# A change to a kernel

A Trainium2 kernel in raw Bass. Each change is traced through the code before it is run; then its result is given, and at the end why.

## The inputs

From the reference program:

~~~python
kernel_name = 'mk_recurrent_d1_jaxref_r8_9545c3'
~~~

The reference program's inputs, by name, type and shape:

~~~text
L0_attn_qkv: float32 [2, 1024, 256]
L0_attn_in_proj: float32 [768, 256]
L0_attn_in_proj_bias: float32 [768]
L0_attn_out_w: float32 [256, 256]
L0_attn_out_b: float32 [256]
L0_attn_alibi_slopes: float32 [16]
L0_ffn_w_norm: float32 [256]
L0_ffn_w_router: float32 [256, 32]
L0_ffn_w_gate: float32 [32, 256, 176]
L0_ffn_w_up: float32 [32, 256, 176]
L0_ffn_w_down: float32 [32, 176, 256]
L0_ffn_sw_gate: float32 [256, 704]
L0_ffn_sw_up: float32 [256, 704]
L0_ffn_sw_down: float32 [704, 256]
L0_ffn_w_shared_gate: float32 [256, 1]
~~~

## The kernel

This version passes the check below. Parts that the changes do not touch are left out, as marked.

~~~python
from contextlib import ExitStack
import concourse.bass as bass
from concourse import mybir
F32 = mybir.dt.float32
BF16 = mybir.dt.bfloat16
I32 = mybir.dt.int32
U32 = mybir.dt.uint32
ALU = mybir.AluOpType
ACT = mybir.ActivationFunctionType
AX_X = mybir.AxisListType.X
P = 128
B, S, D = 2, 1024, 256
T = B * S
NT = T // P
NQ = S // P
KC = D // P
H = 16
DH = D // H
E, TOPK, F, CAP = 32, 4, 176, 128
# ... lines 20 to 23 left out
SCALE = float(DH) ** -0.5
# ... lines 25 to 29 left out
UNITS = B * H
SLOTS = 4
SPLIT_ROWS = 6 * DH
SHIFT = SPLIT_ROWS
ROWS = SHIFT + 3 + 12
BLK = 256
O_BANK, AUX = 5, 6
# ... lines 37 to 43 stand in the diff
AHEAD = 2 * NQ
P1_BANK = [0, 2, 0, 2, 0, 1, 0, 2]
P2_BANK = [4, 4, 4, 4, 3, 3, 3, 3]
def prob_offset(s):
    return s * (s + 1) // 2 * P
def build(nc, x, in_proj, in_b, out_w, out_b, slopes, w_norm, w_router, w_gate, w_up, w_down,
          sw_gate, sw_up, sw_down, w_sg, out):
    ctx = ExitStack()
    with ctx:
        def sb(name, shape, dt=F32):
            return ctx.enter_context(nc.sbuf_tensor(name, shape, dt))
        def sem(name):
            return ctx.enter_context(nc.semaphore(name))
        def dram(name, shape, dt=F32):
            return nc.dram_tensor(name, shape, dt, kind="Internal").ap()
        xf_rows = dram("xf_rows", (T, D))
        moe_rows = dram("moe_rows", (T + CAP, D))
        slot_table = dram("slot_table", (CAP * E, 4), I32)
        q_parts = dram("q_parts", (3, B * D, S), BF16)
        k_parts = dram("k_parts", (3, B * D, S), BF16)
        q_alibi = dram("q_alibi", (UNITS, 15, S), BF16)
        k_alibi = dram("k_alibi", (UNITS, 15, S), BF16)
        att_rows = dram("att_rows", (B * D, S))
        XN = sb("XN", [P, NT, D])
        STACKS = sb("STACKS", [P, 2 * SLOTS, S], BF16)
        stf = STACKS[:, :, :].rearrange("p a s -> p (a s)").bitcast(F32)
        XF = stf.rearrange("p (t d) -> p t d", d=D)
        XNT = sb("XNT", [P, KC, T])
        XFT = sb("XFT", [P, KC, T])
        SH = XNT[:, :, :].rearrange("p a (t d) -> p (a t) d", d=D)
        ATTS = stf.rearrange("p (b a s) -> p b a s", b=B, a=KC)
        VS = sb("VS", [P, UNITS, NQ * DH])
        PB = sb("PB", [P, 2, 36 * P])
        pbf = PB[:, :, :].rearrange("p a n -> p (a n)")
        OH = pbf[:, 0:2048].rearrange("p (t k e) -> p t k e", t=NT, k=TOPK)
        PROD = pbf[:, 2048:4096].rearrange("p (t k e) -> p t k e", t=NT, k=TOPK)
        X = pbf[:, 0:T * D // P].rearrange("p (t d) -> p t d", d=D)
        INW = pbf[:, 0:1536].rearrange("p (a d) -> p a d", a=6)
        OW = pbf[:, 2048:2560].rearrange("p (a d) -> p a d", a=2)
        QV = [pbf[:, 4096 + 512 * r:4096 + 512 * (r + 1)] for r in range(3)]
        SPL = [pbf[:, 5632 + 768 * r:5632 + 768 * (r + 1)].bitcast(BF16).rearrange("p (a t) -> p a t", a=3)
# ... lines 85 to 87 left out
        WG = [sb(f"WG{r}", [P, KC, F]) for r in range(SLOTS)]
        WU = [sb(f"WU{r}", [P, KC, F]) for r in range(SLOTS)]
        WD = [sb(f"WD{r}", [FE, 2, D]) for r in range(SLOTS)]
        SWG = sb("SWG", [P, KC, FS])
        SWU = sb("SWU", [P, KC, FS])
        SWD = sb("SWD", [P, NF, D])
        WIT = sb("WIT", [P, KC, 3 * D + PAD])
        OWT = sb("OWT", [P, KC, D])
# ... lines 96 to 102 stand in the diff
        CNT = sb("CNT", [1, B, NQ])
        IDF = sb("IDF", [P, P])
        IDB = sb("IDB", [P, P], BF16)
# ... lines 106 to 113 left out
        vsb = VS[0:H, :, :].rearrange("p u n -> p (u n)").bitcast(BF16).rearrange("p (a s) -> p a s", s=S)
# ... lines 115 to 160 left out
        IDX = sb("IDX", [P, SLOTS, 4], I32)
# ... lines 162 to 166 left out
        XFB = sb("XFB", [P, KC, BLK])
        SGB = sb("SGB", [P, 2])
        PSB = ctx.enter_context(nc.psum_tensor("PSB", [P, 8, 512], F32))
        psf = PSB[:, :, :].rearrange("p a n -> p (a n)")
# ... lines 171 to 173 left out
        row_loaded = sem("row_loaded")
# ... lines 175 to 180 left out
        xn_ready = sem("xn_ready")
        xf_ready = sem("xf_ready")
        stat_ready = sem("stat_ready")
        ss_ready = sem("ss_ready")
        sqrt_ready = sem("sqrt_ready")
# ... lines 186 to 191 stand in the diff
        slope_rows_ready = sem("slope_rows_ready")
        int_rows_ready = sem("int_rows_ready")
# ... lines 194 to 225 left out
        shared_out = sem("shared_out")
# ... lines 227 to 230 left out
        scale_ready = sem("scale_ready")
        idx_ready = sem("idx_ready")
        xe_loaded = [sem(f"xe_loaded{r}") for r in range(2)]
        xet_ready = sem("xet_ready")
# ... lines 235 to 245 stand in the diff
            return PSB[:, n % 8, :]
        class Link:
            def __init__(self, eng, semaphore):
                self.eng, self.semaphore, self.n = eng, semaphore, 0
            def __call__(self, ins):
                self.n += 1
                ins.then_inc(self.semaphore, 1)
                self.eng.wait_ge(self.semaphore, self.n)
# ... lines 254 to 256 left out
        def unit(it, k, per=1, add=0):
            return it * (SLOTS * per) + (per * k + add)
        def turn(it, k, n, per=1, add=0):
            return it * (SLOTS // n * per) + (per * (k // n) + add)
# ... lines 261 to 269 left out
        def aux_done(it, k, task):
# ... lines 271 to 274 left out
            if task == DN:
                return ye_ready, unit(it, k, 1, 1)
            if task != GU and k % SLOTS == 3:
                return shared_out, turn(it, k, SLOTS, 2, 1 if task == SA else 2)
            return silu_done, silu(it, k, task) + 1
        def phases(eng, phase):
            phase(0, 0, True, True)
            phase(0, 1, False, True)
            with eng.Fori(0, UNITS // SLOTS - 1) as it:
                for k in range(2, SLOTS + 2):
                    phase(it, k, False, True)
            phase(UNITS // SLOTS - 1, 2, False, False)
            phase(UNITS // SLOTS - 1, 3, False, False)
        def is_last(it, k):
            return isinstance(it, int) and unit(it, k) == UNITS - 1
        block = ctx.enter_context(nc.Block())
        @block.sync
        def _(sp):
            x_t = x.rearrange("b (t p) d -> p (b t) d", p=P)
            for g in range(4):
                sp.dma_start(XN[:, 4 * g:4 * g + 4, :], x_t[:, 4 * g:4 * g + 4, :]).then_inc(x_loaded[g], 16)
            sp.dma_start(INW, in_proj.rearrange("(a p) d -> p a d", p=P)).then_inc(w_loaded, 16)
            sp.dma_start(OW, out_w.rearrange("(a p) d -> p a d", p=P)).then_inc(w_loaded, 16)
            sp.dma_start(SL[:, :], slopes.rearrange("(h a) -> h a", a=1)).then_inc(slope_loaded, 16)
# ... lines 299 to 306 stand in the diff
            sp.dma_start(SWG[:, :, :], sw_gate.rearrange("(a p) f -> p a f", p=P)).then_inc(sw_loaded, 16)
            sp.dma_start(SWU[:, :, :], sw_up.rearrange("(a p) f -> p a f", p=P)).then_inc(sw_loaded, 16)
# ... lines 309 to 316 left out
            for b in range(B):
                qa = q_alibi[b * H:(b + 1) * H, 3:15].rearrange("h (p r) s -> h p r s", r=4)
                ka = k_alibi[b * H:(b + 1) * H, 3:15].rearrange("h (p r) s -> h p r s", r=4)
                for dst, r, src in ((qa, 0, None), (qa, 2, None), (ka, 1, None), (ka, 3, None),
                                    (ka, 0, 0), (ka, 2, 1), (qa, 1, 2), (qa, 3, 3)):
                    source = SROW if src is None else \
                        IROW[:, src:src + 1, :].broadcast_to([H, 3, S])
                    sp.dma_start(dst[:, :, r, :], source).then_inc(alibi_stored, 16)
                sp.dma_start(k_alibi[b * H:(b + 1) * H, 0:3], ONER.unsqueeze(1).broadcast_to([H, 3, S]))\
                    .then_inc(alibi_stored, 16)
                sp.dma_start(q_alibi[b * H:(b + 1) * H, 0:3], ZROW.unsqueeze(1).broadcast_to([H, 3, S]))\
                    .then_inc(alibi_stored, 16)
            sp.wait_ge(xn_ready, NT)
            sp.dma_start(moe_rows[0:T].rearrange("(t p) d -> p t d", p=P), XN[:, :, :]).then_inc(moe_started, 16)
# ... lines 331 to 350 stand in the diff
                    if dst is QS:
                        plan = ((0, 0), (1, 1), (2, 2), (3, 0), (4, 1), (5, 0))
                    else:
                        plan = ((0, 0), (1, 0), (2, 0), (3, 1), (4, 1), (5, 2))
                    for r, part in plan:
                        sp.dma_start(t[r * DH:(r + 1) * DH, :], one[part]).then_inc(stack_loaded[slot], 16)
                sp.dma_start(QS[slot][SHIFT:ROWS, :], q_alibi[bass.ds(u, 1)].rearrange("a r s -> (a r) s"))\
# ... lines 358 to 376 stand in the diff
                rows = att_rows[bass.ds(unit(it, k, DH), DH), :].rearrange("d (t q) -> d t q", q=P)
                for c in range(4):
                    sp.dma_start(rows[:, c:NQ - c:NQ - 1 - 2 * c, :], OEV[32 * c:32 * c + DH, k % SLOTS, :, :])\
# ... lines 380 to 386 stand in the diff
            for k in range(SLOTS):
# ... lines 388 to 398 stand in the diff
                sp.dma_start(out_t[:, 2 * g:2 * g + 2, :], X[:, 2 * g:2 * g + 2, :]).then_inc(stored, 16)
            sp.wait_ge(stored, 16 * (NT // 2))
        @block.tensor
        def _(pe):
            def begin(n):
                if n >= 8:
                    pe.wait_ge(pro_free[n % 8], n // 8)
# ... lines 406 to 408 left out
            for m in range(4):
                o = begin(W0 + m)
                for a in range(2):
                    for c in range(KC):
# ... lines 413 to 419 stand in the diff
                    for a in range(2):
                        for c in range(KC):
# ... lines 422 to 431 stand in the diff
                for a in range(8):
                    t = 8 * g + a
                    for c in range(KC):
# ... lines 435 to 441 stand in the diff
                    n = (QK0 if b == 0 else QK1) + j
                    tg, m = 2 * b + j // 4, j % 4
                    o = begin(n)
                    for c in range(KC):
                        ins = pe.matmul(o, WIT[:, c, m * P:(m + 1) * P], XNT[:, c, tg * 512:(tg + 1) * 512],
                                        start=(c == 0), stop=(c == KC - 1))
                    ins.then_inc(pro_ready[n % 8], 1)
            qk(0)
            o = begin(POS0)
            pe.wait_ge(onehot_ready, 1)
            pe.matmul(o, LT[:, :], MB[:, :, :].rearrange("p t e -> p (t e)"), start=True, stop=False)
            pe.matmul(o, ONEB[:, :], MC[:, :, :].rearrange("p t e -> p (t e)"), start=False, stop=True)\
                .then_inc(pro_ready[POS0 % 8], 1)
            qk(1)
            for g in range(8):
                o = begin(V0 + g)
                for a in range(2):
                    t = 2 * g + a
                    for c in range(KC):
                        ins = pe.matmul(o[:, a * D:(a + 1) * D], XNT[:, c, t * P:(t + 1) * P],
                                        WIT[:, c, 2 * D:3 * D], start=(c == 0), stop=(c == KC - 1))
                ins.then_inc(pro_ready[(V0 + g) % 8], 1)
            o = begin(U0)
            pe.wait_ge(tsum_ready, 1)
            pe.wait_ge(row_loaded, 80)
# ... lines 467 to 477 left out
            ins.then_inc(pro_ready[U0 % 8], 1)
            for b in range(8):
                pe.wait_ge(pro_free[b], PRO_TASKS // 8)
            def pass1(it, k, s):
                i = step_tile(s)
                slot = k % SLOTS
                base = P1_BANK[s] * 512
# ... lines 485 to 499 left out
            def pass2(it, k, s, ahead):
                j = step_tile(s)
                slot = k % SLOTS
                base = P2_BANK[s] * 512
# ... lines 504 to 548 left out
            def c_transpose(o, ready, parts_count):
# ... lines 550 to 553 left out
                ins.then_inc(ready, 1)
            def expert_transpose(it, k, o, ready):
# ... lines 556 to 558 left out
                ins.then_inc(ready, 1)
            def expert_up(it, k, o, ready):
# ... lines 561 to 569 left out
                ins.then_inc(ready, 1)
            def expert_down(it, k, o, ready):
# ... lines 572 to 575 left out
                ins.then_inc(ready, 1)
            def shared(it, k, task, part, last):
                slot, which = k % SLOTS, 0 if task == SA else 1
                b, _ = aux(it, k, aux_index(task, last))
                o, ready = PSB[:, AUX + b, :], aux_ready[b]
# ... lines 581 to 598 left out
                if part:
                    ins.then_inc(ready, 1)
# ... lines 601 to 625 left out
                    if s == 6 and not last:
                        c_transpose(*aux_begin(it, k, C), unit(it, k, 1, 2))
            phases(pe, phase)
# ... lines 629 to 644 stand in the diff
            def task(n):
                act.wait_ge(pro_ready[n % 8], n // 8 + 1)
                return bank(n)
            def evacuate(n, dst, src):
                act.activation(dst, src, ACT.Copy).then_inc(pro_free[n % 8], 1)
            act.wait_ge(stat_ready, 1)
            act.activation(NRM[:, 1, :], NRM[:, 0, :], ACT.Sqrt).then_inc(sqrt_ready, 1)
            for m in range(3):
                n = W0 + m
                evacuate(n, WIT[:, :, 2 * m * P:(2 * m + 2) * P].rearrange("p c (a m) -> p a c m", a=2),
                         task(n).rearrange("p (a c m) -> p a c m", a=2, c=KC))
            evacuate(W0 + 3, OWT[:, :, :].rearrange("p c (a m) -> p a c m", a=2),
                     task(W0 + 3).rearrange("p (a c m) -> p a c m", a=2, c=KC))
            for t in range(NT):
                act.wait_ge(xn_ready, t + 1)
                if t >= 2:
                    act.wait_ge(ss_ready, t - 1)
                act.activation(SQJ[:, t % 2, :], XN[:, t, :], ACT.Square, accum_out=SS[:, t:t + 1])\
                    .then_inc(ss_ready, 1)
# ... lines 664 to 692 stand in the diff
                .then_inc(pro_free[U0 % 8], 1)
            def exp1(it, k, s):
                i, par = step_tile(s), k % 2
                base = P1_BANK[s] * 512
                sc = psf[:, base:base + (i + 1) * P]
# ... lines 698 to 700 left out
                act.activation(sc, sc, ACT.Exp, bias=NEGM[:, par, i:i + 1],
                               accum_out=LSUM[:, par, i:i + 1]).then_inc(exp1_done, 1)
            def exp2(it, k, s):
                base = P2_BANK[s] * 512
# ... lines 705 to 707 left out
                act.activation(PB[:, k % 2, prob_offset(s):prob_offset(s) + (s + 1) * P],
                               psf[:, base:base + (s + 1) * P], ACT.Exp).then_inc(exp2_done, 1)
# ... lines 710 to 723 left out
            def shared(it, k, a, task_):
# ... lines 725 to 728 left out
                else:
# ... lines 730 to 732 left out
                    dst = SH[:, t, :] if isinstance(t, int) else SH[:, bass.ds(t, 1), :].rearrange("p o d -> p (o d)")
                    act.activation(dst, o[:, 0:D], ACT.Copy, scale=SGB[:, which:which + 1]).then_inc(shared_out, 1)
# ... lines 735 to 739 left out
            def weigh(it, k, last):
# ... lines 741 to 744 left out
                act.activation(YE[:, k % 2, :], o[:, 0:D], ACT.Copy,
                               scale=IDX[:, k % SLOTS, 1:2].bitcast(F32)).then_inc(ye_ready, 1)
# ... lines 747 to 770 left out
            for g in range(NT // 2):
                act.wait_ge(fin_z, g + 1)
                e = XFT[:, :, :].rearrange("p c n -> p (c n)")[:, 512 * g:512 * (g + 1)]
                act.activation(e, XN[:, 2 * g:2 * g + 2, :].rearrange("p a d -> p (a d)"), ACT.Tanh, scale=0.5).then_inc(fin_e, 1)
        @block.vector
        def _(dve):
# ... lines 777 to 797 left out
            dve.tensor_scalar(NRM[:, 0, :], MV[:, :, 1], LN_EPS, None, ALU.add).then_inc(stat_ready, 1)
# ... lines 799 to 812 left out
            for t in range(NT):
                dve.tensor_scalar(XN[:, t, :], XN[:, t, :], MV[:, t, 0:1], NRM[:, 5, t:t + 1],
                                  ALU.subtract, ALU.mult).then_inc(xn_ready, 1)
            dve.wait_ge(row_loaded, 80)
# ... lines 817 to 819 left out
            dve.tensor_scalar(NR2[:, 0, :], SS[:, :], 1.0 / D, RMS_EPS, ALU.mult, ALU.add).then_inc(stat_ready, 1)
            dve.wait_ge(stat_ready, 2)
            root(NR2, 2)
            dve.wait_ge(xn_ready, NT)
            for t in range(NT):
                dve.scalar_tensor_tensor(out=XF[:, t, :], in0=XN[:, t, :], scalar=NR2[:, 5, t:t + 1],
                                         in1=WN[:, :], op0=ALU.mult, op1=ALU.mult).then_inc(xf_ready, 1)
            for n in (R0, R0 + 1):
                dve.wait_ge(pro_free[n % 8], n // 8 + 1)
# ... lines 829 to 832 left out
            link(dve.tensor_tensor(LS0[:, :, :], LG[:, :, 0:E], V8[:, :, 0:1].broadcast_to([P, NT, E]), ALU.subtract))
            link(dve.tensor_tensor(W4[:, :, :], V8[:, :, 0:TOPK], V8[:, :, 0:1].broadcast_to([P, NT, TOPK]),
                                   ALU.subtract))
# ... lines 836 to 846 left out
            for n in range(W0, W0 + 4):
                dve.wait_ge(pro_free[n % 8], 1)
            link(dve.tensor_tensor(OH, IO32[:, :].unsqueeze(1).unsqueeze(1).broadcast_to([P, NT, TOPK, E]),
                                   IDXF[:, :, :].unsqueeze(3).broadcast_to([P, NT, TOPK, E]), ALU.is_equal))
            link(dve.tensor_tensor(PROD[:, :, 0:2, :], OH[:, :, 0:2, :], OH[:, :, 2:4, :], ALU.add))
            link(dve.tensor_tensor(MB[:, :, :], PROD[:, :, 0, :], PROD[:, :, 1, :], ALU.add))
            link(dve.memset(MC[:, 0, :], 0.0))
            for t in range(1, NT):
                ins = dve.tensor_tensor(MC[:, t, :], MC[:, t - 1, :], MB[:, t - 1, :], ALU.add)
# ... lines 856 to 872 stand in the diff
            dve.wait_ge(token_ids, 3)
            link(dve.tensor_tensor(RWS[:, :, :, 1].bitcast(F32), W4E[:, :, :],
                                   ZR[:, :].unsqueeze(2).broadcast_to([P, NT, TOPK]), ALU.mult))
            link(dve.tensor_scalar(SG[:, :], SGE[:, :], 0.5, 0.5, ALU.mult, ALU.add))
            pos = bank(POS0).rearrange("p (t e) -> p t e", e=E)
            dve.wait_ge(pro_ready[POS0 % 8], POS0 // 8 + 1)
            dve.tensor_tensor(PROD, OH, pos.unsqueeze(2).broadcast_to([P, NT, TOPK, E]), ALU.mult)\
                .then_inc(pro_free[POS0 % 8], 1)
            dve.wait_ge(pro_free[POS0 % 8], POS0 // 8 + 1)
            link(dve.tensor_reduce(PK[:, :, :], PROD, AX_X, ALU.add))
            link(dve.tensor_scalar(BAD[:, :, :], PK[:, :, :], float(CAP), float(CAP * E), ALU.is_ge, ALU.mult))
            link(dve.scalar_tensor_tensor(out=DST[:, :, :], in0=PK[:, :, :], scalar=float(E), in1=IDXF[:, :, :],
                                          op0=ALU.mult, op1=ALU.add))
            link(dve.tensor_tensor(DST2[:, :, :], DST[:, :, :], BAD[:, :, :], ALU.add))
            dve.tensor_copy(DI[:, :, :], DST2[:, :, :].rearrange("p t k -> p k t")).then_inc(dest_ready, 1)
            qk_split(0)
            for n in range(XN0, XN0 + 8):
                dve.wait_ge(pro_free[n % 8], n // 8 + 1)
            link(dve.tensor_reduce(TS[:, :, :], XNT[:, :, :].rearrange("p c (t q) -> p c t q", q=P), AX_X, ALU.add))
            ts = TS[:, :, :].rearrange("p c (b t) -> p c b t", b=B)
            link(dve.memset(XS[:, :, :, NQ - 1], 0.0))
            for t in reversed(range(NQ - 1)):
# ... lines 895 to 900 stand in the diff
                dve.wait_ge(pro_ready[n % 8], n // 8 + 1)
                for a in range(2):
                    t = 2 * g + a
                    b = t // NQ
                    ins = dve.tensor_tensor(VS[:, b * H:(b + 1) * H, DH * (t % NQ):DH * (t % NQ + 1)],
                                            bank(n)[:, a * D:(a + 1) * D].rearrange("p (h d) -> p h d", d=DH),
                                            BV[:, :].rearrange("p (h d) -> p h d", d=DH), ALU.add)
                    if a == 0:
                        link(ins)
                ins.then_inc(pro_free[n % 8], 1)
            def row_max(it, k, s):
                i, par = step_tile(s), k % 2
                base = P1_BANK[s] * 512
# ... lines 914 to 916 left out
                dve.tensor_reduce(NEGM[:, par, i:i + 1], psf[:, base:base + (i + 1) * P], AX_X, ALU.max,
# ... lines 918 to 926 left out
            def silu_up(it, k, a, task_, dst, rows):
# ... lines 928 to 934 left out
                dve.scalar_tensor_tensor(out=RT[0:rows, :], in0=ET[0:rows, z % 2, :], scalar=1.0,
                                         in1=psum[:, 0:BLK], op0=ALU.add, op1=ALU.mult).then_inc(silu_chain, 1)
                dve.wait_ge(silu_chain, n + 1)
                dve.scalar_tensor_tensor(out=dst, in0=RT[0:rows, :], scalar=0.5, in1=psum[:, BLK:2 * BLK],
                                         op0=ALU.mult, op1=ALU.mult).then_inc(silu_done, 1)
# ... lines 940 to 948 left out
            def evacuate_heads(it, k):
# ... lines 950 to 954 left out
                dve.tensor_tensor(OEV[:, slot, :, :], PSB[:, O_BANK, 0:2 * P].rearrange("p (t q) -> p t q", q=P),
                                  ul.unsqueeze(2).broadcast_to([P, 2, P]), ALU.add).then_inc(o_evacuated, 1)
# ... lines 957 to 960 left out
            dve.wait_ge(pro_free[U0 % 8], U0 // 8 + 1)
            def phase(it, k, first, ahead):
                last = is_last(it, k)
                ix = lambda t: aux_index(t, last)
                for s in range(NQ):
# ... lines 966 to 979 left out
                            dve.wait_ge(aux_ready[b], before + 1)
                        silu_up(it, k, ix(GU), GU, HE[:, :, :].rearrange("p f c -> p (f c)"), FE)
# ... lines 982 to 1014 stand in the diff
            link(pool.memset(IDF[:, :], 0.0))
            link(pool.memset(IDB[:, :], 0.0))
            link(pool.memset(MQ[:, :], 0.0))
# ... lines 1018 to 1023 stand in the diff
            pool.affine_select(out=IDB[:, :], in_=IDB[:, :], compare_op=ALU.not_equal, fill=1.0, base=0,
                               pattern=[[-1, P]], channel_multiplier=1).then_inc(mask_ready, 1)
            pool.affine_select(out=MQ[:, :], in_=MQ[:, :], compare_op=ALU.is_ge, fill=MASK, base=0,
                               pattern=[[-1, P]], channel_multiplier=1).then_inc(mask_ready, 1)
            pool.affine_select(out=MK[:, :], in_=MK[:, :], compare_op=ALU.is_ge, fill=MASK, base=0,
                               pattern=[[1, P]], channel_multiplier=-1).then_inc(mask_ready, 1)
            pool.affine_select(out=LT[:, :], in_=LT[:, :], compare_op=ALU.is_gt, fill=0.0, base=0,
                               pattern=[[1, P]], channel_multiplier=-1).then_inc(mask_ready, 1)
            pool.memset(ONER, 1.0).then_inc(alibi_ready, 1)
            for r, pattern in enumerate(([[P, NQ], [0, P]], [[0, NQ], [1, P]], [[-P, NQ], [0, P]],
                                         [[0, NQ], [-1, P]])):
                pool.iota(IROW[:, r, :].rearrange("p (t q) -> p t q", q=P), pattern, base=0, channel_multiplier=0,
# ... lines 1036 to 1038 left out
            pool.iota(IO32[:, :], [[1, E]], base=0, channel_multiplier=0,
                      allow_small_or_imprecise_dtypes=True).then_inc(const_ready, 1)
            link(pool.iota(CNT[:, :, :], [[0, B], [-P, NQ]], base=P * (NQ - 1), channel_multiplier=0,
                           allow_small_or_imprecise_dtypes=True))
            pool.tensor_scalar(CNT[:, :, :], CNT[:, :, :], FLOOR, None, ALU.mult).then_inc(const_ready, 1)
            pool.memset(VH[:, :, :, :], 0.0).then_inc(const_ready, 1)
            link(pool.memset(TI[:, :, :], 0))
            pool.iota(TI[:, :, 2], [[0, E]], base=T, channel_multiplier=1).then_inc(table_tile, 1)
            link(pool.memset(RWS[:, :, :, 3], 0))
            pool.iota(RWS[:, :, :, 0], [[P, NT], [0, TOPK]], base=0, channel_multiplier=1).then_inc(token_ids, 1)
            pool.iota(RWS[:, :, :, 2], [[P, NT], [0, TOPK]], base=0, channel_multiplier=1).then_inc(token_ids, 1)
            pool.memset(RWS[:, :, :, 1], 0).then_inc(token_ids, 1)
            def chain(it, k):
# ... lines 1052 to 1061 left out
                pool.tensor_tensor(cc, NEGM[:, par, :], LNS[:, :], ALU.add).then_inc(c_chain, 1)
                hold(pool, seed_exp, n + 1)
                pool.tensor_tensor(t, lsum, LEX[:, :], ALU.mult).then_inc(c_chain, 1)
                hold(pool, c_chain, unit(it, k, 11, 2))
                pool.tensor_scalar(t, t, -1.0, None, ALU.add).then_inc(c_chain, 1)
                hold(pool, c_chain, unit(it, k, 11, 3))
                pool.tensor_scalar(a, t, -1 / 3, 0.5, ALU.mult, ALU.add).then_inc(c_chain, 1)
                hold(pool, c_chain, unit(it, k, 11, 4))
                pool.tensor_tensor(a, a, t, ALU.mult).then_inc(c_chain, 1)
                hold(pool, c_chain, unit(it, k, 11, 5))
                pool.tensor_scalar(a, a, -1.0, None, ALU.add).then_inc(c_chain, 1)
                hold(pool, c_chain, unit(it, k, 11, 6))
                pool.tensor_tensor(a, a, t, ALU.mult).then_inc(c_chain, 1)
                hold(pool, c_chain, unit(it, k, 11, 7))
                pool.tensor_tensor(cc, cc, a, ALU.add).then_inc(c_chain, 1)
# ... lines 1077 to 1079 left out
                pool.tensor_tensor(t, cc, C3[:, :, 0], ALU.subtract).then_inc(c_chain, 1)
# ... lines 1081 to 1083 left out
                pool.tensor_tensor(C3[:, :, 2], t, C3[:, :, 1], ALU.subtract).then_inc(c_parts_ready, 1)
# ... lines 1085 to 1098 left out
            for n in range(V0, V0 + 8):
                pool.wait_ge(pro_free[n % 8], n // 8 + 1)
            def sbuf_cols(tile, start, n):
                return tile[:, start:start + n] if isinstance(start, int) else tile[:, bass.ds(start, n)]
            def prepare(it, k):
# ... lines 1104 to 1107 left out
                pool.tensor_copy(VH[:, par, :, 0:DH],
                                 sbuf_cols(vflat, unit(it, k, NQ * DH), NQ * DH)
                                 .rearrange("p (t d) -> p t d", d=DH)).then_inc(v_ready, 1)
# ... lines 1111 to 1114 left out
                pool.indirect_dma_start(
                    out=XE[:, par, :], out_offset=None, in_=xf_rows,
                    in_offset=bass.IndirectOffsetOnAxis(ap=IDX[:, slot, 0:1].bitcast(U32), axis=0),
                    bounds_check=T - 1, oob_is_err=False).then_inc(xe_loaded[par], 16)
# ... lines 1119 to 1126 left out
            def scatter(it, k):
# ... lines 1128 to 1132 left out
                pool.indirect_dma_start(
                    out=moe_rows, out_offset=bass.IndirectOffsetOnAxis(ap=IDX[:, slot, 2:3].bitcast(U32), axis=0),
                    in_=YE[:, par, :], in_offset=None, bounds_check=T + CAP - 1, oob_is_err=True,
                    compute_op=ALU.add).then_inc(moe_added, 16)
            prepare(0, 0)
            copy_block(0, 0)
            def phase(it, k, first, ahead):
# ... lines 1140 to 1148 left out
                if k % SLOTS == SLOTS - 1 and not last:
                    b, before = aux(it, k - 1, SB)
                    hold(pool, aux_ready[b], before + 1)
# ... lines 1152 to 1157 stand in the diff
def kernel(**inputs):
    import numpy as _np
    import concourse.bacc as _bacc
# ... lines 1161 to 1168 left out
    args.append(nc.dram_tensor("out_0_dram", (B, S, D), _mybir.dt.float32, kind="ExternalOutput").ap())
# ... lines 1170 to 1172 left out
~~~

## The check

Each version is built for the chip and then run in the instruction-level simulator with its race detector on. The run must end, and the outputs must be finite and agree with the reference within bounds. A version can fail by a data race, a semaphore race, a deadlock, NaN or inf, wrong values, a read of memory that it has not written, or a refusal by the build. The simulator fills memory that was never written with NaN and refuses most reads of bytes that still belong to an earlier tile.

## Change 1, to the kernel above

~~~diff
--- before.py
+++ after.py
@@ -37,7 +37,7 @@
 PAD = 16
 TR, SA, GU, SB, C, DN = range(6)
 AUX_TASKS = 6
-W0, XN0, XF0, R0, QK0, POS0, QK1, V0, U0 = 0, 4, 12, 20, 22, 30, 31, 39, 47
+W0, XF0, R0, XN0, QK0, POS0, QK1, V0, U0 = 0, 4, 12, 14, 22, 30, 31, 39, 47
 PRO_TASKS = 48
 def step_tile(s):
     return NQ - 1 - s
@@ -96,7 +96,8 @@
         RW = sb("RW", [P, KC, E + 1])
         WN = sb("WN", [P, D])
         BV = sb("BV", [P, D])
-        OB = sb("OB", [P, D])
+        OBR = sb("OBR", [1, D])
+        ONEF = sb("ONEF", [1, P])
         BQK = sb("BQK", [P, 4])
         BQS = sb("BQS", [P, 4])
         BVR = sb("BVR", [1, D + PAD])
@@ -186,6 +187,8 @@
         pro_ready = [sem(f"pro_ready{b}") for b in range(8)]
         pro_free = [sem(f"pro_free{b}") for b in range(8)]
         qv_ready = sem("qv_ready")
+        rest_ready = sem("rest_ready")
+        second_ready = sem("second_ready")
         split_ready = sem("split_ready")
         split_stored = [sem(f"split_stored{r}") for r in range(3)]
         alibi_ready = sem("alibi_ready")
@@ -235,11 +238,14 @@
         ye_ready = sem("ye_ready")
         moe_added = sem("moe_added")
         ye_free = sem("ye_free")
-        fin_loaded = sem("fin_loaded")
+        att_loaded = sem("att_loaded")
+        x_again = sem("x_again")
+        moe_loaded = [sem(f"moe_loaded{g}") for g in range(NT // 2)]
+        fin_gate = sem("fin_gate")
+        fin_product = sem("fin_product")
         fin_mm = sem("fin_mm")
         fin_z = sem("fin_z")
         fin_e = sem("fin_e")
-        fin_chain = sem("fin_chain")
         fin_out = sem("fin_out")
         stored = sem("stored")
         def bank(n):
@@ -299,8 +305,9 @@
             sp.dma_start(RW[:, :, 0:E], w_router.rearrange("(a p) e -> p a e", p=P)).then_inc(rw_loaded, 16)
             sp.dma_start(RW[:, :, E:E + 1], w_sg.rearrange("(a p) e -> p a e", p=P),
                          allow_slow_non_contiguous=True).then_inc(rw_loaded, 16)
-            for tile, row in ((WN, w_norm), (BV, in_b[2 * D:3 * D]), (OB, out_b)):
+            for tile, row in ((WN, w_norm), (BV, in_b[2 * D:3 * D])):
                 sp.dma_start(tile[:, :], row.partition_broadcast(P)).then_inc(row_loaded, 16)
+            sp.dma_start(OBR[:, :], out_b.rearrange("(a d) -> a d", a=1)).then_inc(row_loaded, 16)
             sp.dma_start(BVR[:, 0:D], in_b[2 * D:3 * D].rearrange("(a d) -> a d", a=1)).then_inc(row_loaded, 16)
             sp.dma_start(BQK[:, :], in_b[0:2 * D].rearrange("(m p) -> p m", p=P),
                          allow_slow_non_contiguous=True).then_inc(row_loaded, 16)
@@ -331,20 +338,20 @@
             sp.dma_start(moe_rows[T:T + CAP], XN[:, 0, :]).then_inc(moe_started, 16)
             sp.wait_ge(xf_ready, NT)
             sp.dma_start(xf_rows.rearrange("(t p) d -> p t d", p=P), XF).then_inc(xf_stored, 16)
-            for n in range(16):
+            def store_parts(n):
                 b, tg, m = n // 8, n // 4 % 2, n % 4
                 parts = (q_parts if m < 2 else k_parts)
                 r0 = b * D + m % 2 * P
                 sp.wait_ge(split_ready, n + 1)
                 sp.dma_start(parts[:, r0:r0 + P, tg * 512:(tg + 1) * 512].rearrange("a p t -> p a t"), SPL[n % 3])\
                     .then_inc(split_stored[n % 3], 16)
-            for r in range(3):
-                sp.wait_ge(split_stored[r], 16 * len(range(r, 16, 3)))
+            for n in range(8):
+                store_parts(n)
             sp.wait_ge(alibi_stored, 16 * 10 * B)
             sp.wait_ge(xf_stored, 16)
             for n in range(XF0, XF0 + 8):
                 sp.wait_ge(pro_free[n % 8], n // 8 + 1)
-            def load_unit(u_head, u, slot):
+            def load_stack(u_head, u, slot):
                 for dst, rows in ((QS, q_parts), (KS, k_parts)):
                     one = (rows[:, bass.ds(u_head, DH), :])
                     t = dst[slot]
@@ -358,19 +365,33 @@
                     .then_inc(stack_loaded[slot], 16)
                 sp.dma_start(KS[slot][SHIFT:ROWS, :], k_alibi[bass.ds(u, 1)].rearrange("a r s -> (a r) s"))\
                     .then_inc(stack_loaded[slot], 16)
+            def load_expert(u, slot):
                 sp.dma_start(WG[slot][:, :, :], w_gate[bass.ds(u, 1)].rearrange("o (a p) f -> p (o a) f", p=P))\
                     .then_inc(expert_loaded[slot], 16)
                 sp.dma_start(WU[slot][:, :, :], w_up[bass.ds(u, 1)].rearrange("o (a p) f -> p (o a) f", p=P))\
                     .then_inc(expert_loaded[slot], 16)
                 sp.dma_start(WD[slot][:, :, :], w_down[bass.ds(u, 1)].rearrange("o (a p) d -> p (o a) d", p=FE))\
                     .then_inc(expert_loaded[slot], 16)
-            for u in range(3):
-                load_unit(u * DH, u, u)
+            for r in range(3):
+                sp.wait_ge(split_stored[r], 16 * len(range(r, 8, 3)))
+            load_stack(0, 0, 0)
+            for n in range(8, 10):
+                store_parts(n)
+            load_stack(DH, 1, 1)
+            for n in range(10, 16):
+                store_parts(n)
+            for u in (2, 3):
+                load_stack(u * DH, u, u)
+            for u in range(4):
+                load_expert(u, u)
+            for r in range(3):
+                sp.wait_ge(split_stored[r], 16 * len(range(r, 16, 3)))
             def phase(it, k):
                 hold(sp, p2_ready, unit(it, k, NQ))
                 bank_, before = aux(it, k - 1, DN)
                 hold(sp, aux_ready[bank_], before + 1)
-                load_unit(unit(it, k, DH, 3 * DH), unit(it, k, 1, 3), (k + 3) % SLOTS)
+                load_stack(unit(it, k, DH, 3 * DH), unit(it, k, 1, 3), (k + 3) % SLOTS)
+                load_expert(unit(it, k, 1, 3), (k + 3) % SLOTS)
                 store_heads(it, k - 1)
             def store_heads(it, k):
                 hold(sp, o_evacuated, unit(it, k, 1, 1))
@@ -380,7 +401,6 @@
                         .then_inc(o_stored[k % SLOTS], 16)
             for r in range(SLOTS):
                 sp.sem_inc(o_stored[r], 64)
-            load_unit(3 * DH, 3, 3)
             with sp.Fori(0, UNITS // SLOTS - 1) as it:
                 for k in range(1, SLOTS + 1):
                     phase(it, k)
@@ -388,11 +408,13 @@
                 store_heads(UNITS // SLOTS - 1, k)
             for r in range(SLOTS):
                 sp.wait_ge(o_stored[r], 64 * (UNITS // SLOTS + 1))
-            sp.dma_start(ATTS, att_rows.rearrange("(b a p) t -> p b a t", b=B, p=P)).then_inc(fin_loaded, 16)
+            sp.dma_start(ATTS, att_rows.rearrange("(b a p) t -> p b a t", b=B, p=P)).then_inc(att_loaded, 16)
             sp.wait_ge(pv_done, UNITS * NQ)
-            sp.dma_start(X, x_t).then_inc(fin_loaded, 16)
+            sp.dma_start(X, x_t).then_inc(x_again, 16)
             sp.wait_ge(moe_added, 16 * UNITS)
-            sp.dma_start(XN[:, :, :], moe_rows[0:T].rearrange("(t p) d -> p t d", p=P)).then_inc(fin_loaded, 16)
+            moe_t = moe_rows[0:T].rearrange("(t p) d -> p t d", p=P)
+            for g in range(NT // 2):
+                sp.dma_start(XN[:, 2 * g:2 * g + 2, :], moe_t[:, 2 * g:2 * g + 2, :]).then_inc(moe_loaded[g], 16)
             out_t = out.rearrange("b (t p) d -> p (b t) d", p=P)
             for g in range(NT // 2):
                 sp.wait_ge(fin_out, g + 1)
@@ -413,7 +435,7 @@
                         src = INW[:, 2 * m + a, c * P:(c + 1) * P] if m < 3 else OW[:, a, c * P:(c + 1) * P]
                         ins = pe.transpose(o[:, (2 * a + c) * P:(2 * a + c + 1) * P], src, IDF[:, :])
                 ins.then_inc(pro_ready[(W0 + m) % 8], 1)
-            for base, src_t, ready in ((XN0, XN, xn_ready), (XF0, XF, xf_ready)):
+            def transpose_rows(base, src_t, ready):
                 for g in range(8):
                     o = begin(base + g)
                     pe.wait_ge(ready, 2 * g + 2)
@@ -422,10 +444,10 @@
                             ins = pe.transpose(o[:, (2 * a + c) * P:(2 * a + c + 1) * P],
                                                src_t[:, 2 * g + a, c * P:(c + 1) * P], IDF[:, :])
                     ins.then_inc(pro_ready[(base + g) % 8], 1)
+            transpose_rows(XF0, XF, xf_ready)
             pe.wait_ge(rw_loaded, 32)
             for g in range(2):
                 o = begin(R0 + g)
-                pe.wait_ge(pro_free[(XF0 + 4 * g + 3) % 8], (XF0 + 4 * g + 3) // 8 + 1)
                 for q in range(4):
                     n = XF0 + 4 * g + q
                     pe.wait_ge(pro_free[n % 8], n // 8 + 1)
@@ -435,7 +457,8 @@
                         ins = pe.matmul(o[:, 64 * a:64 * a + E + 1], XFT[:, c, t * P:(t + 1) * P], RW[:, c, :],
                                         start=(c == 0), stop=(c == KC - 1))
                 ins.then_inc(pro_ready[(R0 + g) % 8], 1)
-            for n in range(W0, XF0):
+            transpose_rows(XN0, XN, xn_ready)
+            for n in (*range(W0, W0 + 4), *range(XN0, XN0 + 8)):
                 pe.wait_ge(pro_free[n % 8], n // 8 + 1)
             def qk(b):
                 for j in range(8):
@@ -629,16 +652,20 @@
             values(UNITS // SLOTS - 1, SLOTS - 1, 6)
             values(UNITS // SLOTS - 1, SLOTS - 1, 7)
             expert_down(UNITS // SLOTS - 1, SLOTS - 1, *aux_begin(UNITS // SLOTS - 1, SLOTS - 1, DN, True))
-            pe.wait_ge(fin_loaded, 48)
+            pe.wait_ge(att_loaded, 16)
             pe.wait_ge(o_evacuated, UNITS)
             pe.wait_ge(exp2_done, UNITS * NQ)
             for g in range(NT // 2):
+                if g == AUX:
+                    pe.wait_ge(ye_ready, UNITS)
+                    pe.wait_ge(shared_out, 2 * (UNITS // SLOTS))
                 for a in range(2):
                     t = 2 * g + a
                     b, tb = t // NQ, t % NQ
                     for c in range(KC):
                         ins = pe.matmul(PSB[:, g, a * D:(a + 1) * D], ATTS[:, b, c, tb * P:(tb + 1) * P],
-                                        OWT[:, c, :], start=(c == 0), stop=(c == KC - 1))
+                                        OWT[:, c, :], start=(c == 0), stop=False)
+                    ins = pe.matmul(PSB[:, g, a * D:(a + 1) * D], ONEF[:, :], OBR[:, :], start=False, stop=True)
                 ins.then_inc(fin_mm, 1)
         @block.scalar
         def _(act):
@@ -664,29 +691,40 @@
             act.wait_ge(stat_ready, 2)
             act.activation(NR2[:, 1, :], NR2[:, 0, :], ACT.Sqrt).then_inc(sqrt_ready, 1)
             act.preload_act_table_set("exp_and_others")
-            for base, dst in ((XN0, XNT), (XF0, XFT)):
+            def evacuate_rows(base, dst):
                 for g in range(8):
                     n = base + g
                     evacuate(n, dst[:, :, 2 * g * P:(2 * g + 2) * P].rearrange("p c (a m) -> p a c m", a=2),
                              task(n).rearrange("p (a c m) -> p a c m", a=2, c=KC))
+            evacuate_rows(XF0, XFT)
             for g in range(2):
                 n = R0 + g
                 evacuate(n, LG[:, 8 * g:8 * g + 8, :],
                          task(n).rearrange("p (t e) -> p t e", e=64)[:, :, 0:E + 1])
+            evacuate_rows(XN0, XNT)
+            def second_part(i):
+                act.wait_ge(rest_ready, i + 1)
+                act.activation(SPL[i % 3][:, 1, :], QV[i % 3], ACT.Copy).then_inc(second_ready, 1)
             def qk(b):
                 for j in range(8):
                     n, i, m = (QK0 if b == 0 else QK1) + j, 8 * b + j, j % 4
+                    scale = SCALE if m < 2 else 1.0
                     o = task(n)
                     if i >= 3:
                         act.wait_ge(split_ready, i - 2)
-                    act.activation(QV[i % 3], o, ACT.Identity, bias=BQS[:, m:m + 1],
-                                   scale=SCALE if m < 2 else 1.0).then_inc(pro_free[n % 8], 1)
+                        act.wait_ge(split_stored[i % 3], 16 * (i // 3))
+                    act.activation(QV[i % 3], o, ACT.Identity, bias=BQS[:, m:m + 1], scale=scale).then_inc(qv_ready, 1)
+                    act.activation(SPL[i % 3][:, 0, :], o, ACT.Identity, bias=BQS[:, m:m + 1], scale=scale)\
+                        .then_inc(pro_free[n % 8], 1)
+                    if i >= 1:
+                        second_part(i - 1)
             act.wait_ge(router_shifted, 1)
             act.activation(LE[:, :, :], LS0[:, :, :], ACT.Exp).then_inc(router_exp, 1)
             act.activation(W4E[:, :, :], W4[:, :, :], ACT.Exp).then_inc(router_exp, 1)
             act.activation(SGE[:, :], LG[:, :, E], ACT.Tanh, scale=0.5).then_inc(router_exp, 1)
             qk(0)
             qk(1)
+            second_part(15)
             o = task(U0)
             act.activation(UL[:, :, :].rearrange("p (b h) s -> p h b s", b=B),
                            o[:, 0:4 * H].rearrange("p (h b s) -> p h b s", h=H, b=B), ACT.Copy)\
@@ -856,17 +894,18 @@
                 if t < NT - 1:
                     link(ins)
             ins.then_inc(onehot_ready, 1)
+            def third_part(i):
+                dve.wait_ge(second_ready, i + 1)
+                dve.tensor_tensor(SPL[i % 3][:, 2, :], QV[i % 3], SPL[i % 3][:, 1, :], ALU.subtract)\
+                    .then_inc(split_ready, 1)
             def qk_split(b):
                 for j in range(8):
                     n, i = (QK0 if b == 0 else QK1) + j, 8 * b + j
-                    r = i % 3
+                    dve.wait_ge(qv_ready, i + 1)
                     dve.wait_ge(pro_free[n % 8], n // 8 + 1)
-                    if i >= 3:
-                        dve.wait_ge(split_stored[r], 16 * (i // 3))
-                    link(dve.tensor_copy(SPL[r][:, 0, :], QV[r]))
-                    link(dve.tensor_tensor(QV[r], QV[r], SPL[r][:, 0, :], ALU.subtract))
-                    link(dve.tensor_copy(SPL[r][:, 1, :], QV[r]))
-                    dve.tensor_tensor(SPL[r][:, 2, :], QV[r], SPL[r][:, 1, :], ALU.subtract).then_inc(split_ready, 1)
+                    dve.tensor_tensor(QV[i % 3], QV[i % 3], SPL[i % 3][:, 0, :], ALU.subtract).then_inc(rest_ready, 1)
+                    if i >= 1:
+                        third_part(i - 1)
             dve.wait_ge(router_exp, 3)
             link(dve.tensor_reduce(ZS[:, :], LE[:, :, :], AX_X, ALU.add))
             link(dve.reciprocal(ZR[:, :], ZS[:, :]))
@@ -895,6 +934,7 @@
                 link(dve.tensor_tensor(XS[:, :, :, t], XS[:, :, :, t + 1], ts[:, :, :, t + 1], ALU.add))
             dve.tensor_scalar(XS2[:, :, :, :], XS[:, :, :, :], FLOOR, None, ALU.mult).then_inc(tsum_ready, 1)
             qk_split(1)
+            third_part(15)
             dve.wait_ge(alibi_stored, 16 * 10 * B)
             for g in range(8):
                 n = V0 + g
@@ -982,33 +1022,29 @@
                     if s == 7 and not last:
                         b, before = aux(it, k, C)
                         c_rows(it, k + 1, b, before + 1)
+            def gated_output(g):
+                c = slice(512 * g, 512 * (g + 1))
+                dve.wait_ge(fin_e, g + 1)
+                dve.scalar_tensor_tensor(out=zf[:, c], in0=ef[:, c], scalar=1.0, in1=zf[:, c],
+                                         op0=ALU.add, op1=ALU.mult).then_inc(fin_gate, 1)
+                dve.wait_ge(fin_mm, g + 1)
+                dve.wait_ge(fin_gate, g + 1)
+                dve.scalar_tensor_tensor(out=ef[:, c], in0=PSB[:, g, :], scalar=0.5, in1=zf[:, c],
+                                         op0=ALU.mult, op1=ALU.mult).then_inc(fin_product, 1)
             phases(dve, phase)
             clamp(UNITS // SLOTS - 1, SLOTS - 1, NQ - 1)
             evacuate_heads(UNITS // SLOTS - 1, SLOTS - 1)
-            dve.wait_ge(fin_loaded, 48)
             dve.wait_ge(ye_ready, UNITS)
             zf = XN[:, :, :].rearrange("p t d -> p (t d)")
             shf = SH.rearrange("p t d -> p (t d)")
             ef = XFT[:, :, :].rearrange("p c n -> p (c n)")
-            vf = VS[:, :, :].rearrange("p u n -> p (u n)")
-            xall = pbf[:, 0:T * D // P]
-            fin = Link(dve, fin_chain)
             for g in range(NT // 2):
                 c = slice(512 * g, 512 * (g + 1))
+                dve.wait_ge(moe_loaded[g], 16)
                 dve.tensor_tensor(zf[:, c], zf[:, c], shf[:, c], ALU.add).then_inc(fin_z, 1)
-            for g in range(NT // 2):
-                c = slice(512 * g, 512 * (g + 1))
-                dve.wait_ge(fin_e, g + 1)
-                dve.wait_ge(fin_mm, g + 1)
-                fin(dve.scalar_tensor_tensor(out=zf[:, c], in0=ef[:, c], scalar=1.0, in1=zf[:, c],
-                                             op0=ALU.add, op1=ALU.mult))
-                fin(dve.tensor_tensor(vf[:, 0:512].rearrange("p (a d) -> p a d", a=2),
-                                      PSB[:, g, :].rearrange("p (a d) -> p a d", a=2),
-                                      OB[:, :].unsqueeze(1).broadcast_to([P, 2, D]), ALU.add))
-                fin(dve.scalar_tensor_tensor(out=vf[:, 512:1024], in0=vf[:, 0:512], scalar=0.5, in1=zf[:, c],
-                                             op0=ALU.mult, op1=ALU.mult))
-                dve.tensor_tensor(xall[:, c], xall[:, c], vf[:, 512:1024], ALU.add).then_inc(fin_out, 1)
-                dve.wait_ge(fin_out, g + 1)
+                if g >= 1:
+                    gated_output(g - 1)
+            gated_output(NT // 2 - 1)
         @block.gpsimd
         def _(pool):
             link = Link(pool, pool_self)
@@ -1018,6 +1054,7 @@
             link(pool.memset(MK[:, :], 0.0))
             link(pool.memset(ONEB[:, :], 1.0))
             link(pool.memset(LT[:, :], 1.0))
+            link(pool.memset(ONEF[:, :], 1.0))
             link(pool.memset(WIT[:, :, 3 * D:3 * D + PAD], 0.0))
             pool.affine_select(out=IDF[:, :], in_=IDF[:, :], compare_op=ALU.not_equal, fill=1.0, base=0,
                                pattern=[[-1, P]], channel_multiplier=1).then_inc(mask_ready, 1)
@@ -1152,6 +1189,13 @@
                     copy_block(it, k + 1)
             phases(pool, phase)
             scatter(UNITS // SLOTS - 1, SLOTS - 1)
+            pool.wait_ge(x_again, 16)
+            xall = pbf[:, 0:T * D // P]
+            ef = XFT[:, :, :].rearrange("p c n -> p (c n)")
+            for g in range(NT // 2):
+                c = slice(512 * g, 512 * (g + 1))
+                pool.wait_ge(fin_product, g + 1)
+                pool.tensor_tensor(xall[:, c], xall[:, c], ef[:, c], ALU.add).then_inc(fin_out, 1)
 _INS = ['L0_attn_qkv', 'L0_attn_in_proj', 'L0_attn_in_proj_bias', 'L0_attn_out_w', 'L0_attn_out_b',
         'L0_attn_alibi_slopes', 'L0_ffn_w_norm', 'L0_ffn_w_router', 'L0_ffn_w_gate', 'L0_ffn_w_up',
         'L0_ffn_w_down', 'L0_ffn_sw_gate', 'L0_ffn_sw_up', 'L0_ffn_sw_down', 'L0_ffn_w_shared_gate']
~~~

### Trace

1. The diff, in order.
   - Prologue tasks are renumbered: XF0=4, R0=12, XN0=14; QK0=22 is unchanged.
   - OB[P,D] becomes OBR[1,D] plus ONEF[1,P].
   - New semaphores: rest_ready, second_ready, att_loaded, x_again, moe_loaded[8], fin_gate, fin_product. fin_loaded and fin_chain go.
   - SP: the out_b load; `store_parts`; `load_unit` split in two; stacks 0 and 1 load before the later part stores; the final loads are split.
   - PE: XF transposes, router, then XN; final matmuls wait on att_loaded and add a K=1 bias matmul.
   - ACT: the evacuation order; it writes SPL parts 0 and 1.
   - DVE: it does the remainder and part 2; a new final chain.
   - Pool: the ONEF memset and the final add into X.

2. Renumbering. Banks are n%8: W 0..3; XF 4..7,0..3; R 4,5; XN 6,7,0..5; QK0 6,7,0..5. `begin(12)` wants pro_free[4]>=1, which is task 4. `begin(14)` wants pro_free[6]>=1 (task 6), `begin(21)` pro_free[5]>=2 (tasks 5, 13), `begin(29)` pro_free[5]>=3 (5, 13, 21). ACT evacuates W, XF, R, XN in that same order. The removed R wait is repeated by its inner loop, q=0..3. PE's last loop covers W and XN, so all of XNT is ready before qk. DVE's R0 wait is pro_free[4]>=2: tasks 4 and 12. Every count agrees.

3. Can ACT and DVE deadlock around POS0? DVE reaches `qk_split(0)` only after POS0. ACT at i=1 blocks in `second_part(0)` on rest_ready>=1. PE needs only tasks 0..21 freed to issue all of qk(0), then task 22 freed for bank 6; ACT frees it at i=0, before blocking. onehot_ready comes from DVE ahead of its router_exp wait, and ACT's exps precede qk. POS0 runs and DVE goes on. No cycle.

4. The split pipeline. ACT i=3 waits split_ready>=1 and split_stored[0]>=16. third_part(0) is issued at DVE trip 1, after second_ready>=1, given by ACT at i=1. A middle trip, i=8: split_ready>=6 and split_stored[2]>=32 (stores 2 and 5), both already issuable by SP. Store 7 wants split_ready 8, given at DVE trip 8 in `qk_split(1)`; ACT trip 8 does not need store 7. Last: `second_part(15)` then `third_part(15)` give split_ready 16. It drains.

5. Ordering of bytes there. DVE waits qv_ready for QV and pro_free for SPL part 0. ACT reads QV after rest_ready. DVE reads part 1 after second_ready, which also orders its own earlier write of QV. Part 2 overwrites a stored buffer: ACT waited for split_stored before qv_ready. Reuse of QV at i follows third_part(i-3).
   Two activations read bank n, and only the second increments pro_free. Can PE overwrite while the first reads? The Trainium skill's PSUM page calls ScalarE's queue strict FIFO. The kernel's `ss_ready, t - 1` wait also counts on activations finishing in issue order. The second one's completion therefore covers the first.

6. Values of the split: part 0 is bf16 of the same affine result, the remainder is QV minus part 0, part 1 is its bf16, part 2 the rest. This is the old arithmetic.

7. SP's early loads. Units 0 and 1 read rows 0..31 of b=0, from stores 0..7. Waits are 48, 48, 32 for residues 0, 1, 2: stores 0,3,6; 1,4,7; 2,5. Correct. XF aliases STACKS; xf_stored and pro_free for XF are waited first. Units in b=1 load only after all 16 stores are waited (96, 80, 80). Each stack still gets 14 increments of 16.

8. Does main-phase work overwrite SPL in PB while stores 10..15 are in flight? SPL starts at float 5632. Unit 0's exp2 ends at 4608, touching QV[0] only; QV's last reader, third_part(15), precedes the V evacuations, which PE waits for in pro_free>=6. Unit 1 begins at 4608: s=2 covers 4992..5376, s=3 covers 5376..5888 and hits SPL[0].
   A path exists: `sp.sem_inc(o_stored[r], 64)` stands after the full split_stored waits. SP's final wait of 64*(8+1) shows that this increment is the first credit for OEV slots, which evacuate_heads consumes. Values trail by two steps (calls 6 and 7 after the phases), and O_BANK is single, 0:2P. Values (1,0) therefore must follow the evacuation of unit 0, and pass2(1,3) follows them on PE. The exact waits are left out (lines 504 to 548, 950 to 954), but nothing printed opposes the chain.

9. Bias operands. row_loaded is WN, BV, OBR, BVR, BQK = 80, and PE waits 80 before U0. ONEF is linked on Pool before the mask_ready affine_selects; PE's own mask wait lies in left-out lines, while its transposes already need IDF, written after ONEF. lhsT [1,128] and rhs [1,256] are fp32 with K=1 at partition 0: legal. In one bank, half a=0 finishes both products and the bias before a=1's start clears the bits, so no partial sum is lost.

10. Final PSUM banks. Banks 0..4 are covered by exp2_done 256, bank 5 by o_evacuated 32. Banks 6 and 7 were formerly covered through moe_added; now g==6 waits ye_ready 32 and shared_out 16 (two per group of four units, eight groups). Matched.

11. Final chain. zf slice g is 512 columns, the two rows of moe_loaded[g]. ACT's tanh waits fin_z. The gate waits fin_e, which orders zf and ef. The product reads PSB[g] after fin_mm and zf after fin_gate, and overwrites ef after the gate has read it. Pool waits x_again and fin_product, adds in SBUF only, and SP stores on fin_out. DVE's g-1 lag never waits on later work. The value is x + 0.5*(att+b)*(1+tanh(z/2))*z, as before.

12. Space grows by 512 bytes per partition and semaphores by 12. The totals cannot be formed.

13. Weighing: no printed line breaks a count, an order or a value. The riskiest new access is exp2 of unit 1 over SPL during the last part stores, closed by `sp.sem_inc(o_stored[r], 64)` after the split_stored waits. The double read of one bank in ACT's qk is second. The forecast is a pass.

Verdict before the run: it passes the check (chance of passing: 77 in 100).

### Result

The version passed the check.

## Why change 1 passed

A near version failed with a data race:

~~~text
PsumBankConflict: PSUM bank conflict (core 0): PE WRITE(PSB) and the earlier Activation READ(PSB) both use PSUM bank 6, partitions 0-31, and nothing orders them: the earlier instruction is Activation instruction #795 and engine PE is only synchronized with Activation instructions through #794.
Prior Instruction I-3139 : ACT Activation wait:S[scale_ready]>=8 out=[dt.float32@XNT_set+3840:[[4096, 128], [1, 256]]] in=[dt.float32@PSB_set+3072:[[4096, 128], [1, 256]], 0, dt.float32@SGB_set+1:[[2, 128], [1, 1]], 0] func=ActivationFunctionType.Copy  update:S[shared_out]++1
[cut]
~~~

From that version to this one:

~~~diff
--- before.py
+++ after.py
@@ -657,4 +657,7 @@
             pe.wait_ge(exp2_done, UNITS * NQ)
             for g in range(NT // 2):
+                if g == AUX:
+                    pe.wait_ge(ye_ready, UNITS)
+                    pe.wait_ge(shared_out, 2 * (UNITS // SLOTS))
                 for a in range(2):
                     t = 2 * g + a
~~~

The place most easily broken is PE's final loop. It writes `PSB[:, g, :]` for g = 0..7, and banks 6 and 7 are the AUX banks that ACT reads late. Before the change `pe.wait_ge(fin_loaded, 48)` covered them indirectly. The third load was issued after `sp.wait_ge(moe_added, 16 * UNITS)`, behind the last expert's output. The change waits only for `att_loaded` 16, so that cover goes. The lines `if g == AUX:`, `pe.wait_ge(ye_ready, UNITS)` and `pe.wait_ge(shared_out, 2 * (UNITS // SLOTS))` replace it before g = 6.

The near version differs in those lines alone. Its message names PE's write against an ACT Copy reading `PSB_set+3072`, which is 6 * 512, bank 6. The Copy writes `XNT_set+3840`, which is 15 * 256, the last SH tile. It increments `shared_out`, scales by `SGB_set+1` and waits `scale_ready>=8`. PE was synchronised only through Activation #794, and this read is #795. The present target is 2 * 8 = 16, which includes that sixteenth Copy.

The deciding rule is in the message and the Trainium skill's PSUM page: two engines on one bank and quadrant must be ordered. The page says that on trn2 an overlap raises `PSUM_COLLISION` and can return wrong data. Not run on a chip.

The trace in hindsight. The forecast was right. Step 10 decided it: it found that banks 6 and 7 had been covered through `moe_added`, and matched `ye_ready` 32 and `shared_out` 16. The near run lacks both waits: it confirms that bank 6's last shared Copy is then unordered, and does not show which of the two waits is needed. Step 13 ranked unit 1's exp2 over SPL higher; the near run does not bear on that. Step 8 rested on left-out lines for the chain from the `o_stored` credit to exp2, and step 9 on them for PE's mask wait. The pass shows that the checker found no race in either place, nor in the double ACT read of step 5, but not which hidden waits close them.

To carry over. When a late wait is replaced by an earlier one, list every PSUM bank the following writes reuse and find, for each bank's last access on another engine, a wait that covers it, directly or indirectly.
